# A change to a kernel

A Trainium2 kernel in raw Bass. Each change is traced through the code before it is run; then its result is given, and at the end why.

## The inputs

From the reference program:

~~~python
kernel_name = 'mk_rec_standalone_d1_rec_r8_16dac0'
~~~

The reference program's inputs, by name, type and shape:

~~~text
r_keys: float32 [512, 1024, 64]
r_queries: float32 [512, 64]
L0_rec_W_att: float32 [64, 64]
L0_rec_gru_Wx: float32 [64, 192]
L0_rec_gru_Wh: float32 [64, 192]
L0_rec_gru_b_in: float32 [192]
L0_rec_gru_b_rec: float32 [192]
L0_rec_agru_Wx: float32 [64, 128]
L0_rec_agru_Wh: float32 [64, 128]
L0_rec_agru_b: float32 [128]
~~~

## The kernel

This version passes the check below. Parts that the changes do not touch are left out, as marked.

~~~python
from contextlib import ExitStack
import concourse.bass as bass
from concourse import mybir
F32 = mybir.dt.float32
BF16 = mybir.dt.bfloat16
ALU = mybir.AluOpType
ACT = mybir.ActivationFunctionType
AX_X = mybir.AxisListType.X
P = 128
CHUNK = 4
BODY = 2 * CHUNK
def recurrent_attention_kernel(nc, keys_t, queries_t, weight_columns, bias_columns, agru_b_row, out):
    n_chunks, _, chunk_cols = keys_t.shape
    U = weight_columns.shape[0]
    COLS = chunk_cols // CHUNK
    T = n_chunks * CHUNK
    GC = COLS // 2
    GROUPS = (0, 1)
    HALVES = P // U
    TM = T // P
    BM = HALVES * COLS // P
    assert HALVES == 2 and GC == P and T % BODY == 0
    BODIES = T // BODY
    ROW0 = BODY
    PAIRS = 32 // BODY
    outs_dram = nc.dram_tensor("gru_outputs", (BODIES, 2, P, CHUNK, COLS), F32).ap()
    logits_dram = nc.dram_tensor("logits", (T + ROW0, HALVES, COLS), F32).ap()
    attn_dram = nc.dram_tensor("attention", (HALVES, T, COLS), F32).ap()
# ... lines 29 to 31 left out
    with ExitStack() as ctx:
        def sb(name, shape, dtype=F32):
            return ctx.enter_context(nc.sbuf_tensor(name, shape, dtype))
        def bank(name):
            return ctx.enter_context(nc.psum_tensor(name, [P, 512], F32))
        def sem(name):
            return ctx.enter_context(nc.semaphore(name))
        def sems(name):
            return [sem(f"{name}_{'ab'[g]}") for g in GROUPS]
        PARTS = ((0, slice(0, GC // 2)), (1, slice(GC // 2, GC)))
        def part_sems(name):
            return [[sem(f"{name}_{'ab'[g]}{part}") for part, _ in PARTS] for g in GROUPS]
        def parity_sems(name):
            return [[sem(f"{name}_{'ab'[g]}_{('even', 'odd')[parity]}") for parity in range(2)] for g in GROUPS]
        weights = sb("weights", [P, 11, U])
        GX_Z, GX_R, GX_H, GH_Z, GH_R, GH_H, AX_R, AX_C, AH_R, AH_C, ATT = range(11)
        BIASES = 6
        B_R, B_Z, B_RH, B_XH, B_AR, B_AC = range(BIASES)
# ... lines 50 to 71 left out
        attn = sb("attn", [P, 2, CHUNK, COLS])
        attn_rest = sb("attn_rest", [P, 2, COLS])
        a_new = sb("a_new", [P, 2, COLS])
        a_kept = sb("a_kept", [P, 2, COLS])
        state = sb("state", [P, 2, COLS])
        r_bank = [bank(f"r_bank_{'ab'[g]}") for g in GROUPS]
        z_bank = [bank(f"z_bank_{'ab'[g]}") for g in GROUPS]
        c_bank = [bank(f"c_bank_{'ab'[g]}") for g in GROUPS]
# ... lines 80 to 85 left out
        x_loaded = [sem("x_loaded_0"), sem("x_loaded_1")]
        x_used = sem("x_used")
        h_ready, r_summed, rh_summed, z_summed = sems("h_ready"), sems("r_summed"), sems("rh_summed"), sems("z_summed")
        xr_summed, xz_summed, xh_summed = sems("xr_summed"), sems("xz_summed"), sems("xh_summed")
        z_ready, zr_ready = sems("z_ready"), sems("z_rest_ready")
        gated_ready, cand_ready, new_ready = part_sems("gated_ready"), part_sems("cand_ready"), part_sems("new_ready")
# ... lines 92 to 100 left out
        a_loaded = [sem("a_loaded_0"), sem("a_loaded_1")]
        axr_summed, axc_summed, ar_summed, rc_summed = (
            sems(name) for name in ("axr_summed", "axc_summed", "ar_summed", "rc_summed"))
        rest_ready = sem("rest_ready")
        agated_ready, acand_ready = sems("agated_ready"), sems("acand_ready")
        r_ready, ar_ready, anew_ready = parity_sems("r_ready"), parity_sems("ar_ready"), parity_sems("anew_ready")
        s_ready, akept_ready = sems("s_ready"), sems("akept_ready")
        out_stored, table_loaded = sem("out_stored"), sem("table_loaded")
        FIRST, HALF = BODY + 1, BODY // 2
        def seen_by_pe(s, g):
            return s + 2 if g == 0 else (s + 1 if s else FIRST)
        def by_parity(s):
            return s % BODY // 2 + 1
        ANEW = [s // 2 + 1 + s % 2 for s in range(BODY)]
        def gcols(g):
            return slice(g * GC, (g + 1) * GC)
        def hid_part(g):
            return c_bank[g][:, 0:GC]
        def inp_part(g):
            return c_bank[g][:, GC:2 * GC]
        def lanes(half):
            return slice(half * U, (half + 1) * U)
        def h_at(s):
            s = s % BODY
            return h[:, s // CHUNK, s % CHUNK, :]
        def x_at(s):
            s = s % BODY
            return x[:, s // CHUNK, s % CHUNK, :]
        def attn_at(s):
            return attn[:, s // CHUNK, s % CHUNK, :]
        N_WEIGHT_DMAS = HALVES + 1
        N_TURN = TM * BM
        PER_COPY = 4
        N_COPY = N_TURN // PER_COPY
        assert TM == 2 * PER_COPY and BM == 4
        def turn_bank(n):
            return (r_bank + z_bank)[n % 4]
        block = ctx.enter_context(nc.Block())
        @block.sync
        def _(sp):
            def load_x(dram, k, b):
                for half in range(HALVES):
                    rows = lanes(half)
                    src = (dram[k, b, rows] if isinstance(k, int)
                           else dram[bass.ds(k, 1), b, rows].rearrange("a p s c -> (a p) s c"))
                    sp.dma_start(x[lanes(1 - half), b], src).then_inc(x_loaded[b], 16)
            def store_outs(k, b):
                for g in GROUPS:
                    if isinstance(k, int) and b == 1:
                        sp.wait_ge(h_last[g], 1)
                    else:
                        sp.wait_ge(z_summed[g], k * BODY + (CHUNK * (b + 1) + 2))
                dst = (outs_dram[k, b] if isinstance(k, int)
                       else outs_dram[bass.ds(k, 1), b].rearrange("a p s c -> (a p) s c"))
                sp.dma_start(dst, h[:, b]).then_inc(outs_stored[b], 16)
            def store_logits(k):
                sp.wait_ge(logits_copied, k * BODY + BODY)
                for half in range(HALVES):
                    dst = (logit_bodies[k, half] if isinstance(k, int)
                           else logit_bodies[bass.ds(k, 1), half].rearrange("a i c -> (a i) c"))
                    sp.dma_start(dst, logit_rows[half * U:half * U + BODY, :]).then_inc(logits_stored, 16)
            def load_attn(k, b):
                for half in range(HALVES):
                    src = (attn_bodies[k, b, half].rearrange("(a s) c -> a s c", a=1) if isinstance(k, int)
                           else attn_bodies[bass.ds(k, 1), b, half])
                    sp.dma_start(attn[lanes(half), b],
                                 src.broadcast_to((U, CHUNK, COLS))).then_inc(a_loaded[b], 16)
            with nc.allow_non_contiguous_dma("biases of one column each"):
                sp.dma_start(bias_raw[:], bias_columns.rearrange("(a u) n -> a n u", a=1)).then_inc(bias_raw_loaded, 16)
# ... lines 170 to 183 left out
            with sp.Fori(0, BODIES - 1) as k:
                for b in range(2):
                    sp.wait_ge(x_used, k * BODY + CHUNK * (b + 1))
                    load_x(keys, k + 1, b)
                    if b == 0:
                        store_logits(k)
                    store_outs(k, b)
            sp.wait_ge(x_loaded[0], 32 * BODIES)
            sp.sem_inc(x_loaded[0], 32)
            def load_rows(m0, m1, part):
                for half in range(HALVES):
                    sp.dma_start(time_rows[:, m0:m1, half * COLS:(half + 1) * COLS],
                                 logits_dram[ROW0 + m0 * P:ROW0 + m1 * P, half].rearrange("(m p) c -> p m c", p=P)
                                 ).then_inc(rows_loaded[part], 16)
            EARLY = (ROW0 + (TM - 1) * P) // BODY
# ... lines 199 to 203 left out
            store_logits(BODIES)
            sp.wait_ge(logits_stored, 32 * (BODIES + 2))
            load_rows(TM - 1, TM, 1)
            for b in range(2):
                sp.wait_ge(outs_stored[b], 16 * (BODIES + 1))
            sp.wait_ge(x_used, T)
            sp.wait_ge(x_last, 1)
            for b in range(2):
# ... lines 212 to 220 left out
                load_attn(0, b)
            sp.wait_ge(attn_stored[1], 16 * HALVES)
            with sp.Fori(0, BODIES - 1) as k:
                for b in range(2):
                    sp.wait_ge(x_used, k * BODY + (T + CHUNK * (b + 1)))
                    load_x(outs_dram, k + 1, b)
                    for g in GROUPS:
                        sp.wait_ge(s_ready[g], k * BODY + (CHUNK * (b + 1) + 1))
                    sp.wait_ge(rest_ready, k * BODY + (CHUNK * (b + 1) + 1))
                    load_attn(k + 1, b)
            for loaded, count in ((x_loaded[0], 2 * BODIES + 1), (a_loaded[0], BODIES)):
                sp.wait_ge(loaded, 32 * count)
                sp.sem_inc(loaded, 32)
            for g in GROUPS:
                sp.wait_ge(s_ready[g], T + 1)
            sp.dma_start(out, state[:, (T - 1) % 2, :]).then_inc(out_stored, 16)
            sp.wait_ge(out_stored, 16)
        @block.gpsimd
        def _(pool):
            nc.gpsimd.memset(ident[:], 0.0).then_inc(id_zeroed, 1)
            pool.wait_ge(id_zeroed, 1)
            nc.gpsimd.affine_select(out=ident[:], in_=ident[:], compare_op=ALU.not_equal, fill=1.0, base=0,
                                    pattern=[[-1, P]], channel_multiplier=1).then_inc(id_ready, 1)
            for g in GROUPS:
                pool.sem_inc(kept_ready[g], 1)
                pool.sem_inc(prod_ready[g], 1)
                nc.gpsimd.memset(a_kept[:, 1, gcols(g)], 0.0).then_inc(akept_ready[g], 1)
            pool.wait_ge(qw_ready, 1)
            def product(s, g):
                nc.gpsimd.tensor_tensor(prod[:, (s - 1) % BODY, gcols(g)], h_at(s - 1)[:, gcols(g)], qw[:, gcols(g)],
                                        ALU.mult).then_inc(prod_ready[g], 1)
            with pool.Fori(0, T, BODY) as t0:
                for s in range(BODY):
                    due = t0 + (s + 2)
                    if s % 4 == 0:
                        summed = t0 + (s + 5)
                    for g in GROUPS:
                        pool.wait_ge(z_ready[g], due)
                        nc.gpsimd.tensor_tensor(kept[:, g], z_gate[:, g], h_at(s - 1)[:, gcols(g)],
                                                ALU.mult).then_inc(kept_ready[g], 1)
                        if g == 0 and s % 4 == 0:
                            pool.wait_ge(logits_summed, summed)
                        product(s, g)
            for g in GROUPS:
                pool.wait_ge(h_last[g], 1)
                product(BODY, g)
            with pool.Fori(0, T, BODY) as t0:
                for s in range(BODY):
                    done, due = t0 + (s + 1), t0 + (s + 2)
                    for g in GROUPS:
                        pool.wait_ge(s_ready[g], done)
                        if g == 0:
                            pool.wait_ge(rest_ready, due)
                        nc.gpsimd.tensor_tensor(a_kept[:, s % 2, gcols(g)], attn_rest[:, s % 2, gcols(g)],
                                                state[:, (s - 1) % 2, gcols(g)], ALU.mult).then_inc(akept_ready[g], 1)
        @block.scalar
        def _(act):
            for g in GROUPS:
                act.sem_inc(z_ready[g], 1)
                act.sem_inc(zr_ready[g], FIRST)
            act.sem_inc(r_ready[1][1], HALF)
            act.sem_inc(ar_ready[1][1], HALF)
            act.sem_inc(rest_ready, 1)
            act.wait_ge(consts_ready, 3)
            nc.scalar.activation(r_gate[:, 0, 0:1], prod[:, BODY - 2, 0:1], ACT.Sigmoid).then_inc(table_loaded, 1)
            act.wait_ge(table_loaded, 1)
            def copy_logits(t0):
                act.wait_ge(logits_summed, t0 + (BODY + 2))
                act.wait_ge(logits_stored, t0 * PAIRS + 32)
                nc.scalar.activation(logit_rows[:], logit_bank[:, 0:COLS], ACT.Copy).then_inc(logits_copied, BODY)
            with act.Fori(0, T, BODY) as t0:
                for s in range(BODY):
                    if s == 2:
                        copy_logits(t0)
                    due = t0 + (s + 2)
                    for g in GROUPS:
                        act.wait_ge(r_summed[g], due)
                        nc.scalar.activation(r_gate[:, g], r_bank[g][:, 0:GC], ACT.Sigmoid).then_inc(r_ready[g][s % 2], 1)
                        act.wait_ge(z_summed[g], due)
                        nc.scalar.activation(z_gate[:, g], z_bank[g][:, 0:GC], ACT.Sigmoid).then_inc(z_ready[g], 1)
                        nc.scalar.activation(z_rest[:, g], z_bank[g][:, 0:GC], ACT.Sigmoid,
                                             scale=-1.0).then_inc(zr_ready[g], 1)
            copy_logits(T)
            for m in range(BM):
                act.wait_ge(stat_ready, m + 1)
                nc.scalar.activation(batch_rows[:, m], batch_rows[:, m], ACT.Exp, bias=softmax_stat[:, 1, m:m + 1],
                                     accum_out=softmax_stat[:, 2, m:m + 1]).then_inc(exp_ready, 1)
            nc.scalar.activation(r_gate[:, 0, 0:1], prod[:, BODY - 2, 0:1], ACT.Sigmoid).then_inc(table_loaded, 1)
            act.wait_ge(table_loaded, 2)
            for m in range(BM):
                act.wait_ge(back, 2 * m + 2)
                nc.scalar.activation(time_rows[:, PER_COPY:, m * P:(m + 1) * P],
                                     turn_bank(2 * m + 1)[:].rearrange("p (k c) -> p k c", k=PER_COPY),
                                     ACT.Copy).then_inc(back_copied_late, 1)
            def rest(s):
                nc.scalar.activation(attn_rest[:, s % 2], attn_at(s % BODY), ACT.Copy, bias=1.0,
                                     scale=-1.0).then_inc(rest_ready, 1)
            act.wait_ge(a_loaded[0], 32)
            rest(0)
            with act.Fori(0, T, BODY) as t0:
                for s in range(BODY):
                    done, due = t0 + (s + 1), t0 + (s + 2)
                    for g in GROUPS:
                        act.wait_ge(ar_summed[g], due)
                        nc.scalar.activation(r_gate[:, g], r_bank[g][:, 0:GC], ACT.Sigmoid).then_inc(ar_ready[g][s % 2], 1)
                        if g == 0:
                            act.wait_ge(akept_ready[1], done)
                            if (s + 1) % CHUNK == 0:
                                act.wait_ge(a_loaded[(s + 1) // CHUNK % 2], t0 * PAIRS + 32 * (1 + (s + 1) // BODY))
                            rest(s + 1)
        @block.vector
        def _(dve):
            nc.vector.memset(bias_w[:], 0.0).then_inc(split_done, 1)
            nc.vector.memset(ones[:], 1.0).then_inc(consts_ready, 1)
            nc.vector.memset(row_sum[:], 0.0).then_inc(sel_zeroed, 1)
            nc.vector.memset(prod[:, BODY - 2], 0.0).then_inc(consts_ready, 1)
            dve.wait_ge(sel_zeroed, 1)
# ... lines 338 to 350 left out
            nc.vector.tensor_tensor(bias_left[:, 1], bias_left[:, 0], bias_part[:, 1], ALU.subtract).then_inc(split_done, 1)
            dve.wait_ge(split_done, 6)
            nc.vector.tensor_copy(bias_part[:, 2], bias_left[:, 1]).then_inc(split_done, 1)
            dve.wait_ge(qw_summed, 1)
            nc.vector.tensor_copy(qw[:], logit_bank[:, 0:COLS]).then_inc(qw_ready, 1)
            for g in GROUPS:
                for q in (*gated_ready[g], cand_ready[g][0], *new_ready[g], agated_ready[g]):
                    dve.sem_inc(q, 1)
                for q in (cand_ready[g][1], acand_ready[g]):
                    dve.sem_inc(q, FIRST)
                nc.vector.memset(h_at(-1)[:, gcols(g)], 0.0).then_inc(h_ready[g], 1)
                nc.vector.memset(a_new[:, 1, gcols(g)], 0.0).then_inc(anew_ready[g][1], 1)
                dve.sem_inc(anew_ready[g][1], HALF)
                if g == 1:
                    dve.sem_inc(anew_ready[g][0], HALF)
            nc.vector.memset(state[:, 1, gcols(0)], 0.0).then_inc(s_ready[0], 1)
            def vec_parts(g):
                return vec_bank[:, g * GC:(g + 1) * GC], vec_bank[:, (2 + g) * GC:(3 + g) * GC]
            def gru_gated(due, s, g):
                dve.wait_ge(rh_summed[g], due)
                dve.wait_ge(r_ready[g][s % 2], by_parity(s))
                for part, c in PARTS:
                    nc.vector.tensor_tensor(gated[:, g, c], hid_part(g)[:, c], r_gate[:, g, c],
                                            ALU.mult).then_inc(gated_ready[g][part], 1)
            def gru_cand(due, s, g):
                cand, _ = vec_parts(g)
                for part, c in PARTS:
                    dve.wait_ge(gated_ready[g][part], due)
                    nc.vector.tensor_tensor(cand[:, c], inp_part(g)[:, c], gated[:, g, c],
                                            ALU.add).then_inc(cand_ready[g][part], 1)
            def gru_new(due, s, g):
                cand, new = vec_parts(g)
                for part, c in PARTS:
                    dve.wait_ge(cand_ready[g][part], (due, s % BODY + 2)[part])
                    if part == 0:
                        dve.wait_ge(zr_ready[g], s % BODY + 2)
                    nc.vector.scalar_tensor_tensor(new[:, c], cand[:, c], 0.0, z_rest[:, g, c],
                                                   ALU.max, ALU.mult).then_inc(new_ready[g][part], 1)
            def gru_h(due, stored, s, g):
                _, new = vec_parts(g)
                for part, c in PARTS:
                    dve.wait_ge(new_ready[g][part], due)
                    if part == 0:
                        dve.wait_ge(kept_ready[g], due)
                        if g == 0 and s % CHUNK == 0:
                            dve.wait_ge(outs_stored[s // CHUNK % 2], stored)
                    last = nc.vector.tensor_tensor(h_at(s)[:, gcols(g)][:, c], new[:, c], kept[:, g, c], ALU.add)
                last.then_inc(h_ready[g], 1)
            for s in range(T):
                for g in GROUPS:
# ... lines 401 to 404 left out
            for n in range(N_COPY):
# ... lines 406 to 409 left out
                if part == 1:
# ... lines 411 to 413 left out
                    nc.vector.tensor_scalar(softmax_stat[:, 1, m:m + 1], softmax_stat[:, 0, m:m + 1], -1.0, None,
                                            ALU.mult).then_inc(stat_ready, 1)
            for m in range(BM):
                dve.wait_ge(exp_ready, m + 1)
                nc.vector.reciprocal(softmax_stat[:, 3, m:m + 1], softmax_stat[:, 2, m:m + 1]).then_inc(stat_ready, 1)
                dve.wait_ge(stat_ready, BM + m + 1)
                nc.vector.tensor_scalar(batch_rows[:, m], batch_rows[:, m], softmax_stat[:, 3, m:m + 1], None,
                                        ALU.mult).then_inc(probs_ready, 1)
            for m in range(BM):
                dve.wait_ge(back, 2 * m + 1)
                nc.vector.tensor_copy(time_rows[:, 0:PER_COPY, m * P:(m + 1) * P],
                                      turn_bank(2 * m)[:].rearrange("p (k c) -> p k c", k=PER_COPY)
                                      ).then_inc(back_copied, 1)
            def agru_gated(due, s, g):
                dve.wait_ge(ar_ready[g][s % 2], by_parity(s))
                dve.wait_ge(rc_summed[g], due)
                nc.vector.tensor_tensor(gated[:, g], hid_part(g), r_gate[:, g], ALU.mult).then_inc(agated_ready[g], 1)
            def agru_cand(due, s, g):
                cand, _ = vec_parts(g)
                dve.wait_ge(agated_ready[g], due)
                dve.wait_ge(axc_summed[g], due)
                nc.vector.tensor_tensor(cand, z_bank[g][:, 0:GC], gated[:, g], ALU.add).then_inc(acand_ready[g], 1)
            def agru_new(due, pairs, s, g):
                cand, _ = vec_parts(g)
                dve.wait_ge(acand_ready[g], s % BODY + 2)
                if g == 0 and s % CHUNK == 0:
                    dve.wait_ge(a_loaded[s // CHUNK % 2], pairs)
                nc.vector.scalar_tensor_tensor(a_new[:, s % 2, gcols(g)], cand, 0.0, attn_at(s % BODY)[:, gcols(g)],
                                               ALU.max, ALU.mult).then_inc(anew_ready[g][s % 2], 1)
            def agru_sum(done, s, g):
                dve.wait_ge(akept_ready[g], done)
                dve.wait_ge(anew_ready[g][s % 2], ANEW[s % BODY])
                nc.vector.tensor_tensor(state[:, s % 2, gcols(g)], a_new[:, s % 2, gcols(g)],
                                        a_kept[:, s % 2, gcols(g)], ALU.add).then_inc(s_ready[g], 1)
            for s in range(T):
                loaded = 32 * (s // BODY + 1)
                agru_gated(s + 2, s, 0)
                agru_sum(s + 1, s - 1, 1)
                agru_cand(s + 2, s, 0)
                agru_new(s + 2, loaded, s, 0)
                agru_gated(s + 2, s, 1)
                agru_sum(s + 2, s, 0)
                agru_cand(s + 2, s, 1)
                agru_new(s + 2, loaded, s, 1)
            agru_sum(T + 1, T - 1, 1)
        @block.tensor
        def _(pe):
            def own(dst, w, moving, start, stop):
                for half in range(HALVES):
                    last = nc.tensor.matmul(dst[lanes(half)], weights[lanes(half), w], moving[lanes(half)],
                                            start=start, stop=stop, skip_group_check=True)
                return last
            def from_x(dst, w, moving, start, then=None):
                for half in range(HALVES):
                    if half == 1 and then:
                        pe.wait_ge(*then)
                    last = nc.tensor.matmul(dst[lanes(half)], weights[lanes(1 - half), w], moving[lanes(1 - half)],
                                            start=start, stop=False, skip_group_check=True)
                return last
            def add_bias(dst, part, stop=False, taken=None):
                for half in range(HALVES):
                    last = nc.tensor.matmul(dst[lanes(half)], bias_w[lanes(1 - half), part], ones[lanes(1 - half)],
                                            start=False, stop=stop, skip_group_check=True)
                    if half == 0 and taken:
                        last.then_inc(*taken)
                return last
            def alone():
                pe.wait_ge(consts_ready, 3)
            counts = [pe.alloc_register(f"pe_count_{i}") for i in range(4)]
            pe.wait_ge(w_loaded, 16 * N_WEIGHT_DMAS)
            own(logit_bank[:, 0:COLS], ATT, q_t[:], True, True).then_inc(qw_summed, 1)
            for g in GROUPS:
                for q in (r_summed[g], rh_summed[g], z_summed[g], ar_summed[g], rc_summed[g], axc_summed[g]):
# ... lines 487 to 490 left out
            pe.wait_ge(bias_loaded, 16 * 3 * HALVES)
            def gru_x_r(g, s, first_taken=None, taken=None):
                last = from_x(r_bank[g][:, 0:GC], GX_R, x_at(s)[:, gcols(g)], True)
                if first_taken:
                    last.then_inc(*first_taken)
                add_bias(r_bank[g][:, 0:GC], B_R, taken=taken).then_inc(xr_summed[g], 1)
            def gru_x_z(g, s, first_taken=None, taken=None):
                last = from_x(z_bank[g][:, 0:GC], GX_Z, x_at(s)[:, gcols(g)], True)
                if first_taken:
                    last.then_inc(*first_taken)
                add_bias(z_bank[g][:, 0:GC], B_Z, taken=taken).then_inc(xz_summed[g], 1)
            def gru_x_h(g, s, then=None, used=None, first_taken=None, taken=None):
                from_x(inp_part(g), GX_H, x_at(s)[:, gcols(g)], True, then)
                last = add_bias(inp_part(g), B_XH, taken=used)
                if first_taken:
                    last.then_inc(*first_taken)
                add_bias(hid_part(g), B_RH, taken=taken).then_inc(xh_summed[g], 1)
            def logit(i, g, last):
                for half in range(HALVES):
                    mm = nc.tensor.matmul(logit_bank[lanes(half), gcols(g)],
                                          row_sum[lanes(half), BODY - 1 - i:BODY - 1 - i + U],
                                          prod[lanes(half), i, gcols(g)],
                                          start=(i == 0 and g == 0), stop=last, skip_group_check=True)
                return mm
            pe.wait_ge(x_loaded[0], 32)
            gru_x_r(0, 0)
            gru_x_z(0, 0)
            gru_x_h(0, 0)
            pe.wait_ge(xr_summed[0], 1)
            for g in GROUPS:
                for q in (zr_ready[g], cand_ready[g][1], acand_ready[g]):
                    pe.wait_ge(q, FIRST)
                pe.wait_ge(anew_ready[g][1], HALF + 1)
            for q in (anew_ready[1][0], r_ready[1][1], ar_ready[1][1]):
                pe.wait_ge(q, HALF)
            copied, loads = counts[:2]
            pe.reg_mov(copied, BODY)
            pe.reg_mov(loads, 32)
            with pe.Fori(0, T, BODY):
                for s in range(BODY):
                    for g in GROUPS:
# ... lines 532 to 534 left out
                        pe.wait_ge(h_ready[g], s + 1)
                        own(r_bank[g][:, 0:GC], GH_R, hs, False, True).then_inc(r_summed[g], 1)
                        pe.wait_ge(r_ready[o][(n - 1) % 2], by_parity(n - 1))
                        if g == 1 and n % CHUNK == 0:
                            pe.wait_ge(x_loaded[n // CHUNK % 2], loads)
                        gru_x_r(o, n, (zr_ready[g], -BODY) if first else (h_ready[g], -BODY) if final else None,
                                (cand_ready[g][1], -BODY) if first else None)
                        if g == 1 and n == CHUNK:
                            pe.reg_add(loads, loads, 32)
                        pe.wait_ge(xz_summed[g], s + 1)
                        own(z_bank[g][:, 0:GC], GH_Z, hs, False, True).then_inc(z_summed[g], 1)
                        pe.wait_ge(xh_summed[g], s + 1)
                        own(hid_part(g), GH_H, hs, False, True).then_inc(rh_summed[g], 1)
                        pe.wait_ge(zr_ready[o], seen_by_pe(s, o))
                        gru_x_z(o, n, (xz_summed[g], -BODY) if final else None, (xh_summed[g], -BODY) if final else None)
                        pe.wait_ge(prod_ready[g], s + 1)
# ... lines 551 to 557 left out
                        elif final:
                            mm.then_inc(prod_ready[g], -BODY)
                        pe.wait_ge(cand_ready[o][1], seen_by_pe(s, o))
                        seen = (r_ready[o][(n - 1) % 2], -HALF) if (n - 1) % BODY >= BODY - 2 else None
                        used = (x_used, CHUNK) if g == 0 and s % CHUNK == CHUNK - 1 else None
# ... lines 563 to 576 left out
            for g in GROUPS:
                pe.wait_ge(zr_ready[g], FIRST)
            for n in range(N_COPY):
                part, m = n // BM, n % BM
# ... lines 581 to 584 left out
                for k in range(PER_COPY):
                    last = nc.tensor.transpose(turn_bank(n)[:, k * P:(k + 1) * P],
                                               time_rows[:, part * PER_COPY + k, m * P:(m + 1) * P], ident[:])
                last.then_inc(turned, 1)
            for n in range(N_COPY):
                m, part = n // 2, n % 2
# ... lines 591 to 593 left out
                for k in range(PER_COPY):
                    last = nc.tensor.transpose(turn_bank(n)[:, k * P:(k + 1) * P],
                                               batch_rows[:, m, (part * PER_COPY + k) * P:(part * PER_COPY + k + 1) * P],
                                               ident[:])
                last.then_inc(back, 1)
            pe.wait_ge(back_copied, BM)
            pe.wait_ge(back_copied_late, BM)
            def agru_x_r(g, s, first_taken=None):
                last = from_x(r_bank[g][:, 0:GC], AX_R, x_at(s)[:, gcols(g)], True)
                if first_taken:
                    last.then_inc(*first_taken)
                add_bias(r_bank[g][:, 0:GC], B_AR).then_inc(axr_summed[g], 1)
            def agru_x_c(g, s, used=None, taken=None):
                last = from_x(z_bank[g][:, 0:GC], AX_C, x_at(s)[:, gcols(g)], True)
                if used:
                    last.then_inc(*used)
                add_bias(z_bank[g][:, 0:GC], B_AC, True, taken).then_inc(axc_summed[g], 1)
            def from_kept(g, s):
                return a_kept[:, (s - 1) % 2, gcols(g)]
            pe.wait_ge(x_loaded[0], 32 * (BODIES + 2))
            agru_x_r(0, 0)
            agru_x_c(0, 0)
            pe.wait_ge(akept_ready[0], 1)
            own(c_bank[0][:, 0:GC], AH_C, from_kept(0, 0), True, False)
            pe.wait_ge(axr_summed[0], 1)
            own(r_bank[0][:, 0:GC], AH_R, from_kept(0, 0), False, False)
            count, loads = counts[:2], counts[2:]
            def agru_state(g, s, n):
                ns = a_new[:, (s - 1) % 2, gcols(g)]
                o = 1 - g
                pe.wait_ge(anew_ready[g][(s - 1) % 2], ANEW[s - 1])
                own(r_bank[g][:, 0:GC], AH_R, ns, False, True).then_inc(ar_summed[g], 1)
                pe.wait_ge(ar_ready[o][(n - 1) % 2], by_parity(n - 1))
                if g == 1 and n % CHUNK == 0:
                    b = n // CHUNK % 2
                    pe.wait_ge(x_loaded[b], loads[b])
                    pe.reg_add(loads[b], loads[b], 32)
                agru_x_r(o, n, (acand_ready[g], -BODY) if s == 0 else None)
                own(hid_part(g), AH_C, ns, False, True).then_inc(rc_summed[g], 1)
            def agru_ahead(g, s, n):
                o = 1 - g
                alone()
                pe.wait_ge(agated_ready[o], count[n % 2])
                pe.wait_ge(akept_ready[o], count[n % 2])
                last = own(hid_part(o), AH_C, from_kept(o, n), True, False)
                seen = (n - 2) % BODY
                if seen in (BODY - 2, BODY - 1):
                    last.then_inc(anew_ready[o][seen % 2], -HALF)
                pe.wait_ge(axr_summed[o], n + 1)
                last = own(r_bank[o][:, 0:GC], AH_R, from_kept(o, n), False, False)
                if (n - 1) % BODY >= BODY - 2:
                    last.then_inc(ar_ready[o][(n - 1) % 2], -HALF)
                pe.wait_ge(acand_ready[o], seen_by_pe(s, o))
                agru_x_c(o, n, (x_used, CHUNK) if g == 0 and s % CHUNK == CHUNK - 1 else None,
                         (axr_summed[o], -BODY) if s == BODY - 1 else None)
            pe.reg_mov(count[0], 1)
            pe.reg_mov(loads[1], 32 * (BODIES + 1))
            pe.reg_mov(loads[0], 32 * (BODIES + 3))
            agru_state(0, 0, 0)
            with pe.Fori(0, T, BODY):
                for s in range(BODY):
                    agru_ahead(0, s, s)
                    pe.reg_add(count[(s + 1) % 2], count[s % 2], 1)
                    agru_state(1, s, s + 1)
                    agru_ahead(1, s, s + 1)
                    agru_state(0, (s + 1) % BODY, s + 1 if s < BODY - 1 else 0)
def kernel(r_keys, r_queries, L0_rec_W_att, L0_rec_gru_Wx, L0_rec_gru_Wh, L0_rec_gru_b_in, L0_rec_gru_b_rec,
           L0_rec_agru_Wx, L0_rec_agru_Wh, L0_rec_agru_b):
    import numpy as np
    import concourse.bacc as bacc
    from concourse.bass_utils import run_bass_kernel_spmd
    B, T, E = r_keys.shape
    half = B // 2
    keys = np.asarray(r_keys).reshape(2, half, T // CHUNK, CHUNK, E)
    arrays = {
        "keys_t": keys.transpose(2, 0, 4, 3, 1).reshape(T // CHUNK, 2 * E, CHUNK * half),
        "queries_t": np.asarray(r_queries).reshape(2, half, -1).transpose(0, 2, 1).reshape(-1, half),
        "weight_columns": np.concatenate([np.asarray(w) for w in (
            L0_rec_gru_Wx, L0_rec_gru_Wh, L0_rec_agru_Wx, L0_rec_agru_Wh, np.asarray(L0_rec_W_att).T)], axis=1),
        "bias_columns": np.concatenate([np.asarray(b).reshape(-1, E) for b in (
            L0_rec_gru_b_in, L0_rec_gru_b_rec, L0_rec_agru_b)]).T,
        "agru_b_row": np.tile(np.asarray(L0_rec_agru_b).reshape(1, 2, 1, E), (1, 1, 2, 1)).reshape(1, 2, 2 * E),
    }
    arrays = {k: np.ascontiguousarray(v) for k, v in arrays.items()}
    nc = bacc.Bacc("TRN2", target_bir_lowering=False, num_devices=1)
    args = [nc.dram_tensor(f"in_{k}", v.shape, F32, kind="ExternalInput").ap() for k, v in arrays.items()]
    out = nc.dram_tensor("out_state", (2 * E, half), F32, kind="ExternalOutput").ap()
    recurrent_attention_kernel(nc, *args, out)
    r = run_bass_kernel_spmd(nc, [{f"in_{k}": v for k, v in arrays.items()}], core_ids=[0])
    state = r.results[0]["out_state"]
    return np.ascontiguousarray(state.reshape(2, E, half).transpose(0, 2, 1).reshape(B, E))
~~~

## The check

Each version is built for the chip and then run in the instruction-level simulator with its race detector on. The run must end, and the outputs must be finite and agree with the reference within bounds. A version can fail by a data race, a semaphore race, a deadlock, NaN or inf, wrong values, a read of memory that it has not written, or a refusal by the build. The simulator fills memory that was never written with NaN and refuses most reads of bytes that still belong to an earlier tile. The race detector takes semaphore waits and drains, with what follows from them, as order. Queue order serves between TensorE's matmuls and transposes, except in the row-tile case below; on another engine it does not order a compute instruction's write after an earlier compute instruction's read, whatever the distance. It also counts as data races, when nothing orders them, two engines on one PSUM bank and 32-partition quadrant, reads included; two matmuls from different row tiles of one tiling mode into one bank and quadrant; and two Pool instructions in which different Q7 cores both read or both write the same 16 partitions, the cores being counted from each operand's start partition. A wait on an engine's compute instruction covers its earlier compute instructions. Most reads of SBUF or PSUM bytes last written under another tensor's name are refused, padding included.

## Change 1, to the kernel above

~~~diff
--- before.py
+++ after.py
@@ -224,15 +224,14 @@
                 for b in range(2):
                     sp.wait_ge(x_used, k * BODY + (T + CHUNK * (b + 1)))
                     load_x(outs_dram, k + 1, b)
-                    for g in GROUPS:
-                        sp.wait_ge(s_ready[g], k * BODY + (CHUNK * (b + 1) + 1))
                     sp.wait_ge(rest_ready, k * BODY + (CHUNK * (b + 1) + 1))
+                    sp.wait_ge(s_ready[1], k * BODY + (CHUNK * (b + 1) + 1))
                     load_attn(k + 1, b)
             for loaded, count in ((x_loaded[0], 2 * BODIES + 1), (a_loaded[0], BODIES)):
                 sp.wait_ge(loaded, 32 * count)
                 sp.sem_inc(loaded, 32)
-            for g in GROUPS:
-                sp.wait_ge(s_ready[g], T + 1)
+            sp.wait_ge(acand_ready[1], T + 1)
+            sp.wait_ge(s_ready[1], T + 1)
             sp.dma_start(out, state[:, (T - 1) % 2, :]).then_inc(out_stored, 16)
             sp.wait_ge(out_stored, 16)
         @block.gpsimd
@@ -244,7 +243,9 @@
             for g in GROUPS:
                 pool.sem_inc(kept_ready[g], 1)
                 pool.sem_inc(prod_ready[g], 1)
-                nc.gpsimd.memset(a_kept[:, 1, gcols(g)], 0.0).then_inc(akept_ready[g], 1)
+                for parity in (1, 0):
+                    nc.gpsimd.memset(a_kept[:, parity, gcols(g)], 0.0).then_inc(akept_ready[g], 1)
+            nc.gpsimd.memset(state[:, 1, gcols(1)], 0.0).then_inc(s_ready[1], 1)
             pool.wait_ge(qw_ready, 1)
             def product(s, g):
                 nc.gpsimd.tensor_tensor(prod[:, (s - 1) % BODY, gcols(g)], h_at(s - 1)[:, gcols(g)], qw[:, gcols(g)],
@@ -264,22 +265,27 @@
             for g in GROUPS:
                 pool.wait_ge(h_last[g], 1)
                 product(BODY, g)
+            def next_kept(s, g):
+                nc.gpsimd.tensor_tensor(a_kept[:, (s + 1) % 2, gcols(g)], attn_rest[:, (s + 1) % 2, gcols(g)],
+                                        state[:, s % 2, gcols(g)], ALU.mult).then_inc(akept_ready[g], 1)
             with pool.Fori(0, T, BODY) as t0:
                 for s in range(BODY):
-                    done, due = t0 + (s + 1), t0 + (s + 2)
-                    for g in GROUPS:
-                        pool.wait_ge(s_ready[g], done)
-                        if g == 0:
-                            pool.wait_ge(rest_ready, due)
-                        nc.gpsimd.tensor_tensor(a_kept[:, s % 2, gcols(g)], attn_rest[:, s % 2, gcols(g)],
-                                                state[:, (s - 1) % 2, gcols(g)], ALU.mult).then_inc(akept_ready[g], 1)
+                    due = t0 + (s + 2)
+                    pool.wait_ge(acand_ready[1], due)
+                    pool.wait_ge(rest_ready, due)
+                    next_kept(s, 0)
+                    pool.wait_ge(anew_ready[1][s % 2], ANEW[s])
+                    pool.wait_ge(akept_ready[1], due)
+                    nc.gpsimd.tensor_tensor(state[:, s % 2, gcols(1)], a_new[:, s % 2, gcols(1)],
+                                            a_kept[:, s % 2, gcols(1)], ALU.add).then_inc(s_ready[1], 1)
+                    pool.wait_ge(s_ready[1], due)
+                    next_kept(s, 1)
         @block.scalar
         def _(act):
             for g in GROUPS:
                 act.sem_inc(z_ready[g], 1)
                 act.sem_inc(zr_ready[g], FIRST)
             act.sem_inc(r_ready[1][1], HALF)
-            act.sem_inc(ar_ready[1][1], HALF)
             act.sem_inc(rest_ready, 1)
             act.wait_ge(consts_ready, 3)
             nc.scalar.activation(r_gate[:, 0, 0:1], prod[:, BODY - 2, 0:1], ACT.Sigmoid).then_inc(table_loaded, 1)
@@ -315,8 +321,6 @@
             def rest(s):
                 nc.scalar.activation(attn_rest[:, s % 2], attn_at(s % BODY), ACT.Copy, bias=1.0,
                                      scale=-1.0).then_inc(rest_ready, 1)
-            act.wait_ge(a_loaded[0], 32)
-            rest(0)
             with act.Fori(0, T, BODY) as t0:
                 for s in range(BODY):
                     done, due = t0 + (s + 1), t0 + (s + 2)
@@ -354,15 +358,12 @@
             dve.wait_ge(qw_summed, 1)
             nc.vector.tensor_copy(qw[:], logit_bank[:, 0:COLS]).then_inc(qw_ready, 1)
             for g in GROUPS:
-                for q in (*gated_ready[g], cand_ready[g][0], *new_ready[g], agated_ready[g]):
+                for q in (*gated_ready[g], cand_ready[g][0], *new_ready[g], agated_ready[g], acand_ready[g]):
                     dve.sem_inc(q, 1)
-                for q in (cand_ready[g][1], acand_ready[g]):
-                    dve.sem_inc(q, FIRST)
+                dve.sem_inc(cand_ready[g][1], FIRST)
                 nc.vector.memset(h_at(-1)[:, gcols(g)], 0.0).then_inc(h_ready[g], 1)
                 nc.vector.memset(a_new[:, 1, gcols(g)], 0.0).then_inc(anew_ready[g][1], 1)
                 dve.sem_inc(anew_ready[g][1], HALF)
-                if g == 1:
-                    dve.sem_inc(anew_ready[g][0], HALF)
             nc.vector.memset(state[:, 1, gcols(0)], 0.0).then_inc(s_ready[0], 1)
             def vec_parts(g):
                 return vec_bank[:, g * GC:(g + 1) * GC], vec_bank[:, (2 + g) * GC:(3 + g) * GC]
@@ -435,33 +436,33 @@
                 nc.vector.tensor_tensor(cand, z_bank[g][:, 0:GC], gated[:, g], ALU.add).then_inc(acand_ready[g], 1)
             def agru_new(due, pairs, s, g):
                 cand, _ = vec_parts(g)
-                dve.wait_ge(acand_ready[g], s % BODY + 2)
+                dve.wait_ge(acand_ready[g], s + 2)
                 if g == 0 and s % CHUNK == 0:
                     dve.wait_ge(a_loaded[s // CHUNK % 2], pairs)
                 nc.vector.scalar_tensor_tensor(a_new[:, s % 2, gcols(g)], cand, 0.0, attn_at(s % BODY)[:, gcols(g)],
                                                ALU.max, ALU.mult).then_inc(anew_ready[g][s % 2], 1)
-            def agru_sum(done, s, g):
-                dve.wait_ge(akept_ready[g], done)
-                dve.wait_ge(anew_ready[g][s % 2], ANEW[s % BODY])
-                nc.vector.tensor_tensor(state[:, s % 2, gcols(g)], a_new[:, s % 2, gcols(g)],
-                                        a_kept[:, s % 2, gcols(g)], ALU.add).then_inc(s_ready[g], 1)
+            def agru_sum(due, s):
+                dve.wait_ge(akept_ready[0], due)
+                dve.wait_ge(anew_ready[0][s % 2], ANEW[s % BODY])
+                nc.vector.tensor_tensor(state[:, s % 2, gcols(0)], a_new[:, s % 2, gcols(0)],
+                                        a_kept[:, s % 2, gcols(0)], ALU.add).then_inc(s_ready[0], 1)
             for s in range(T):
                 loaded = 32 * (s // BODY + 1)
                 agru_gated(s + 2, s, 0)
-                agru_sum(s + 1, s - 1, 1)
                 agru_cand(s + 2, s, 0)
                 agru_new(s + 2, loaded, s, 0)
                 agru_gated(s + 2, s, 1)
-                agru_sum(s + 2, s, 0)
+                agru_sum(s + 2, s)
                 agru_cand(s + 2, s, 1)
                 agru_new(s + 2, loaded, s, 1)
-            agru_sum(T + 1, T - 1, 1)
         @block.tensor
         def _(pe):
-            def own(dst, w, moving, start, stop):
+            def own(dst, w, moving, start, stop, *taken):
                 for half in range(HALVES):
                     last = nc.tensor.matmul(dst[lanes(half)], weights[lanes(half), w], moving[lanes(half)],
                                             start=start, stop=stop, skip_group_check=True)
+                    if half < len(taken) and taken[half]:
+                        last.then_inc(*taken[half])
                 return last
             def from_x(dst, w, moving, start, then=None):
                 for half in range(HALVES):
@@ -518,11 +519,10 @@
             gru_x_h(0, 0)
             pe.wait_ge(xr_summed[0], 1)
             for g in GROUPS:
-                for q in (zr_ready[g], cand_ready[g][1], acand_ready[g]):
+                for q in (zr_ready[g], cand_ready[g][1]):
                     pe.wait_ge(q, FIRST)
                 pe.wait_ge(anew_ready[g][1], HALF + 1)
-            for q in (anew_ready[1][0], r_ready[1][1], ar_ready[1][1]):
-                pe.wait_ge(q, HALF)
+            pe.wait_ge(r_ready[1][1], HALF)
             copied, loads = counts[:2]
             pe.reg_mov(copied, BODY)
             pe.reg_mov(loads, 32)
@@ -598,65 +598,77 @@
                 last.then_inc(back, 1)
             pe.wait_ge(back_copied, BM)
             pe.wait_ge(back_copied_late, BM)
-            def agru_x_r(g, s, first_taken=None):
-                last = from_x(r_bank[g][:, 0:GC], AX_R, x_at(s)[:, gcols(g)], True)
-                if first_taken:
-                    last.then_inc(*first_taken)
+            def agru_x_r(g, n):
+                from_x(r_bank[g][:, 0:GC], AX_R, x_at(n)[:, gcols(g)], True)
                 add_bias(r_bank[g][:, 0:GC], B_AR).then_inc(axr_summed[g], 1)
-            def agru_x_c(g, s, used=None, taken=None):
-                last = from_x(z_bank[g][:, 0:GC], AX_C, x_at(s)[:, gcols(g)], True)
+            def agru_x_c(g, n, used=None, taken=None):
+                last = from_x(z_bank[g][:, 0:GC], AX_C, x_at(n)[:, gcols(g)], True)
                 if used:
                     last.then_inc(*used)
                 add_bias(z_bank[g][:, 0:GC], B_AC, True, taken).then_inc(axc_summed[g], 1)
-            def from_kept(g, s):
-                return a_kept[:, (s - 1) % 2, gcols(g)]
-            pe.wait_ge(x_loaded[0], 32 * (BODIES + 2))
-            agru_x_r(0, 0)
-            agru_x_c(0, 0)
-            pe.wait_ge(akept_ready[0], 1)
-            own(c_bank[0][:, 0:GC], AH_C, from_kept(0, 0), True, False)
-            pe.wait_ge(axr_summed[0], 1)
-            own(r_bank[0][:, 0:GC], AH_R, from_kept(0, 0), False, False)
-            count, loads = counts[:2], counts[2:]
-            def agru_state(g, s, n):
-                ns = a_new[:, (s - 1) % 2, gcols(g)]
-                o = 1 - g
-                pe.wait_ge(anew_ready[g][(s - 1) % 2], ANEW[s - 1])
-                own(r_bank[g][:, 0:GC], AH_R, ns, False, True).then_inc(ar_summed[g], 1)
-                pe.wait_ge(ar_ready[o][(n - 1) % 2], by_parity(n - 1))
-                if g == 1 and n % CHUNK == 0:
+            def a_cols(t, s, g):
+                return t[:, s % 2, gcols(g)]
+            def half_taken(q, s):
+                return (q[s % 2], -HALF) if s % BODY >= BODY - 2 else None
+            def first_r(s, taken=None):
+                pe.wait_ge(axr_summed[0], s + 2)
+                own(r_bank[0][:, 0:GC], AH_R, a_cols(a_kept, s, 0), False, False, None, taken)
+            def first_new(s):
+                pe.wait_ge(anew_ready[0][s % 2], ANEW[s])
+                own(r_bank[0][:, 0:GC], AH_R, a_cols(a_new, s, 0), False, True).then_inc(ar_summed[0], 1)
+                agru_x_c(0, s + 1, None, half_taken(ar_ready[0], s))
+            def second_r(s, taken=None):
+                pe.wait_ge(axr_summed[1], s + 2)
+                own(r_bank[1][:, 0:GC], AH_R, a_cols(a_kept, s, 1), False, False,
+                    half_taken(anew_ready[1], s - 1), taken)
+            def first_sum(s):
+                pe.wait_ge(s_ready[0], s + 2)
+                own(hid_part(0), AH_C, a_cols(state, s, 0), True, True).then_inc(rc_summed[0], 1)
+                own(hid_part(1), AH_C, a_cols(a_kept, s, 1), True, False,
+                    half_taken(anew_ready[0], s), half_taken(ar_ready[1], s))
+            def second_new(s, n, m):
+                pe.wait_ge(anew_ready[1][s % 2], ANEW[s])
+                own(r_bank[1][:, 0:GC], AH_R, a_cols(a_new, s, 1), False, True).then_inc(ar_summed[1], 1)
+                pe.wait_ge(ar_ready[0][(n - 1) % 2], by_parity(n - 1))
+                if n % CHUNK == 0:
                     b = n // CHUNK % 2
                     pe.wait_ge(x_loaded[b], loads[b])
                     pe.reg_add(loads[b], loads[b], 32)
-                agru_x_r(o, n, (acand_ready[g], -BODY) if s == 0 else None)
-                own(hid_part(g), AH_C, ns, False, True).then_inc(rc_summed[g], 1)
-            def agru_ahead(g, s, n):
-                o = 1 - g
-                alone()
-                pe.wait_ge(agated_ready[o], count[n % 2])
-                pe.wait_ge(akept_ready[o], count[n % 2])
-                last = own(hid_part(o), AH_C, from_kept(o, n), True, False)
-                seen = (n - 2) % BODY
-                if seen in (BODY - 2, BODY - 1):
-                    last.then_inc(anew_ready[o][seen % 2], -HALF)
-                pe.wait_ge(axr_summed[o], n + 1)
-                last = own(r_bank[o][:, 0:GC], AH_R, from_kept(o, n), False, False)
-                if (n - 1) % BODY >= BODY - 2:
-                    last.then_inc(ar_ready[o][(n - 1) % 2], -HALF)
-                pe.wait_ge(acand_ready[o], seen_by_pe(s, o))
-                agru_x_c(o, n, (x_used, CHUNK) if g == 0 and s % CHUNK == CHUNK - 1 else None,
-                         (axr_summed[o], -BODY) if s == BODY - 1 else None)
-            pe.reg_mov(count[0], 1)
+                agru_x_r(0, n)
+                own(hid_part(1), AH_C, a_cols(a_new, s, 1), False, True,
+                    (s_ready[0], -BODY) if s == BODY - 1 and n > 1 else None).then_inc(rc_summed[1], 1)
+                agru_x_c(1, m, (x_used, CHUNK) if m % CHUNK == CHUNK - 1 else None)
+            count, loads = counts[:2], counts[2:]
+            pe.wait_ge(x_loaded[0], 32 * (BODIES + 2))
+            for g in GROUPS:
+                agru_x_r(g, 0)
+                pe.wait_ge(akept_ready[g], 1)
+                pe.wait_ge(axr_summed[g], 1)
+                own(r_bank[g][:, 0:GC], AH_R, a_cols(a_kept, 1, g), False, False)
+            pe.wait_ge(anew_ready[0][1], ANEW[BODY - 1])
+            own(r_bank[0][:, 0:GC], AH_R, a_cols(a_new, 1, 0), False, True).then_inc(ar_summed[0], 1)
+            agru_x_c(0, 0)
+            pe.wait_ge(s_ready[0], 1)
+            own(hid_part(0), AH_C, a_cols(state, 1, 0), True, True).then_inc(rc_summed[0], 1)
+            own(hid_part(1), AH_C, a_cols(a_kept, 1, 1), True, False, (anew_ready[0][1], -HALF))
+            pe.reg_mov(count[0], 2)
             pe.reg_mov(loads[1], 32 * (BODIES + 1))
             pe.reg_mov(loads[0], 32 * (BODIES + 3))
-            agru_state(0, 0, 0)
+            second_new(BODY - 1, 1, 0)
             with pe.Fori(0, T, BODY):
                 for s in range(BODY):
-                    agru_ahead(0, s, s)
+                    final = s == BODY - 1
+                    alone()
+                    pe.wait_ge(akept_ready[0], count[s % 2])
+                    first_r(s, (axr_summed[0], -BODY) if final else None)
+                    pe.wait_ge(ar_ready[1][s % 2], by_parity(s))
+                    agru_x_r(1, s + 1)
+                    first_new(s)
+                    pe.wait_ge(akept_ready[1], count[s % 2])
                     pe.reg_add(count[(s + 1) % 2], count[s % 2], 1)
-                    agru_state(1, s, s + 1)
-                    agru_ahead(1, s, s + 1)
-                    agru_state(0, (s + 1) % BODY, s + 1 if s < BODY - 1 else 0)
+                    second_r(s, (axr_summed[1], -BODY) if final else None)
+                    first_sum(s)
+                    second_new(s, s + 2, s + 1)
 def kernel(r_keys, r_queries, L0_rec_W_att, L0_rec_gru_Wx, L0_rec_gru_Wh, L0_rec_gru_b_in, L0_rec_gru_b_rec,
            L0_rec_agru_Wx, L0_rec_agru_Wh, L0_rec_agru_b):
     import numpy as np
~~~

### Trace

1. Hunks in order.
 - SP: the wait on `s_ready[0]` before `load_attn` goes; the final store waits on `acand_ready[1]` and `s_ready[1]`.
 - Pool setup: `a_kept` memset in both parities, `state[:, 1, gcols(1)]` memset.
 - Pool loop: `next_kept(s, g)` writes `a_kept` for s+1, and Pool now sums `state` of group 1.
 - Scalar: `ar_ready[1][1]` loses its HALF preset; `act.wait_ge(a_loaded[0], 32)` and `rest(0)` go.
 - Vector: `acand_ready` starts at 1 and counts to T+1, `anew_ready[1][0]` loses its preset, `agru_sum` handles group 0 only.
 - PE: `own` takes `*taken`; the setup waits shrink; the second phase is rebuilt over `r_bank`, `z_bank`, `c_bank`, `a_kept`, `a_new` and `state`.
 Sizes: U=64, COLS=256, GC=128, T=1024, BODY=8, HALF=4, FIRST=9, ANEW=[1,2,2,3,3,4,4,5].

2. SP. Does `s_ready[1] >= ...` cover the group 0 readers of attn? The group 1 sum of step s follows Pool's `acand_ready[1] >= s+2`. On Vector, `agru_cand(s,1)` comes after `agru_new(s,0)`, and a wait covers the engine's earlier instructions. The group 1 `agru_new` is covered by `anew_ready[1]`. The scalar reader is covered by `rest_ready`. At the end, `acand_ready[1]` reaches 1+1024 = T+1, which also covers `agru_sum(T-1)`. Both halves of `state` are complete before the store.

3. Pool counts. Two memsets give `akept_ready[g]` = 2, and `next_kept(s,g)` makes it s+3. A sum at s waits for s+2, so `a_kept(s)` is present: 2 at s=0 (the zero memset), 6 at s=4, 1025 at s=1023. Step 0 uses zeros in slot 0, which is right since the prior state is zero, so `rest(0)` has no remaining reader. `next_kept(0)` reads `attn_rest` slot 1 and waits `rest_ready >= 2`, which is preset 1 plus `rest(1)`. The Pool tensor_tensor operands are all SBUF, and legal.

4. Scalar. Which wait now orders `rest(1)` after the first load of attn? At loop s=0, g=0 the sequence is `act.wait_ge(ar_summed[g], due)` with due=2, the Sigmoid, `act.wait_ge(akept_ready[1], done)` with done=1, then the test `(s + 1) % CHUNK == 0`, false since 1 % 4 = 1, then `rest(s + 1)`. That reads `attn_at(1)`, which is `attn[:, 0, 1, :]`, bytes that `load_attn(0, 0)` writes by DMA. The first scalar wait on `a_loaded` in the loop comes at s=3, for chunk 1.

5. Could the order be inherited? `akept_ready[1] >= 1` is met by Pool's setup memset, long before. `ar_summed[0] >= 2` is met by PE's prelude matmul. Before it PE waits `back_copied`, `back_copied_late`, `x_loaded[0] >= 32 * (BODIES + 2)`, `akept_ready[g] >= 1`, `axr_summed[g] >= 1` and `anew_ready[0][1] >= 5`. The last is HALF plus the memset's 1. The starting increment of `ar_summed` is in left-out lines; had it been absent, the old loop's due=2 would not have matched one prelude increment either.

6. Do any of those imply `a_loaded[0] >= 32`? `x_loaded[0]` counts loads of x, not of attn. The Trainium skill's DMA page says DMAs are not ordered among themselves and that only the full completion count shows data has landed, and the x loads counted here are issued before `load_attn(0, 0)`, so they say nothing of that attn load. Vector does wait `a_loaded[0] >= 32` in `agru_new` at s=0, but its first increment that the scalar engine could see feeds `first_new(0)`, giving `ar_summed[0]` = 3, needed only at s=1. The g=1 wait `ar_summed[1] >= 2` comes after `rest(1)`, and its prelude `second_new(7, 1, 0)` does not use Vector's second-phase results anyway. Nothing printed orders the read after the DMA write.

7. Timing. The attention must be stored to DRAM and reloaded, each DMA with about 2 µs fixed cost, while PE's prelude needs only the last turn-back copies and a few small matmuls. The read can well occur before the data land; then it is a read of never-written bytes of `attn`. `attn` has no other printed writer. The unordered pair exists whichever comes first.

8. PE banks, briefly. `agru_x_r(1, s+1)` follows `ar_ready[1][s % 2]`, so the Sigmoid has read r_bank[1]. `agru_x_c(0, s+1)` follows `anew_ready[0]`, which follows the cand read of z_bank[0]. `first_sum(s)` starts hid_part(1) after `s_ready[0] >= s+2`; Vector issues that sum after `agru_gated(s,1)`, the last reader of c_bank[1]. These close.

9. PE takes. `anew_ready[1][1]` starts at 5 and falls to 1 at `second_r(0)`; Pool wants 2 at s=1 and 5 at s=7. The next take, at step 8, follows `akept_ready[1] >= 10`, which follows Pool's wait. `anew_ready[1][0]` runs 0 to 4 and is taken at `second_r(7)`. `s_ready[0]` reaches 9 at s=7 and drops to 1. `ar_ready[1]` reaches 4 in each parity and is taken in `first_r`'s successor `second_r`/`first_sum`.

10. Correction to step 9: the takes of `ar_ready[1]` sit only in `first_sum`, at s=6 and 7; Vector's `agru_gated(s,1)` has already waited there, since `s_ready[0]` comes from a later sum. The counts stay consistent.

11. Weighing: the recurrence order and the counters appear sound. The removed `act.wait_ge(a_loaded[0], 32)` guarded more than `rest(0)`: it also covered `rest(1)` to `rest(3)`. The forecast is a data race between the scalar read of attn chunk 0 and the SP load. NaN or an unwritten read is the same fault under another name, ranked below it.

Verdict before the run: it fails with a data race (chance of passing: 7 in 100).

### Result

The version read memory that it had not written, or went out of bounds.

~~~text
RuntimeError: Attempt to read data for sbuf tensor attn (id: 29) accessed memory that's uninitialized
~~~

## Trying a fix

Steps 4 and 6 found this fault: the refused read of `attn` (id: 29) is the one in `rest(1)`, left without an order after `load_attn(0, 0)`. The repair has to give Scalar back `act.wait_ge(a_loaded[0], 32)` before its loop; the call `rest(0)` can stay removed.

~~~diff
--- before.py
+++ after.py
@@ -322,4 +322,5 @@
                 nc.scalar.activation(attn_rest[:, s % 2], attn_at(s % BODY), ACT.Copy, bias=1.0,
                                      scale=-1.0).then_inc(rest_ready, 1)
+            act.wait_ge(a_loaded[0], 32)
             with act.Fori(0, T, BODY) as t0:
                 for s in range(BODY):
~~~

The full count of 32 covers both half loads of chunk 0, so `rest(1)` to `rest(3)` read landed bytes; the wait at s=3 covers chunk 1. The next increments of `a_loaded[0]` follow `rest_ready >= 5`, hence this wait, so it adds no semaphore race. `rest_ready` still reaches s+2 at step s, and both first loads precede the SP loop, so no deadlock appears. The remaining risk is a second fault in the rebuilt PE and Pool phase that the refusal hid. Chance of passing: 88 in 100.

The patched version deadlocked.

~~~text
DeadlockException: Deadlock detected!
simulate(): machine quiescent with 37 timeline(s) still parked — deadlock:
  core 0 I-58611: parked on DeviceAcquire { device: Engine { engine: PE, component: WAIT_STAGE }, role: OTHER, parts: DeviceParts { mask: 65535, mode: 0 } }
  core 0 I-58611: parked on SemWait { wait: SyncWait { sync_type: semaphore, id: 187, ant_name: Some("ar_ready_a_even"), wait_mode: sem_ge_imm, wait_value: Some(1), wait_reg: None }, receive_overhead_ns: 29 }
  core 0 I-58612: parked on DeviceAcquire { device: Engine { engine: PE, component: WAIT_STAGE }, role: OTHER, parts: DeviceParts { mask: 65535, mode: 0 } }
  core 0 I-58613: parked on DeviceAcquire { device: Engine { engine: PE, component: WAIT_STAGE }, role: OTHER, parts: DeviceParts { mask: 65535, mode: 0 } }
[cut]
~~~

### A second try, on top of the first

The unwritten read is gone; a deadlock it hid now shows. The message, cut, names PE waiting for `ar_ready_a_even` >= 1. The change's `second_new(s, s + 2, s + 1)` waits for group 0's Sigmoid of step s+1. In the last body at s=7, n=9 asks for `by_parity(8)` = 1. `first_new(6)` took 4 from that semaphore, and Scalar's loop ends at step T-1, so the Sigmoid of step T never comes. Earlier bodies get it from the next body. A repair can supply this last increment, once `first_new` has finished on `r_bank[0]`, since `agru_x_r` follows there from other row tiles. Scalar can wait for `ar_summed[0]` >= T+2 after its loop and increment; weakening PE's wait would lose the order in every body. No other PE wait of that step asks for step T.

~~~diff
--- before.py
+++ after.py
@@ -334,4 +334,6 @@
                                 act.wait_ge(a_loaded[(s + 1) // CHUNK % 2], t0 * PAIRS + 32 * (1 + (s + 1) // BODY))
                             rest(s + 1)
+            act.wait_ge(ar_summed[0], T + 2)
+            act.sem_inc(ar_ready[0][0], 1)
         @block.vector
         def _(dve):
~~~

`ar_summed[0]` likely starts at 1; the prelude and 1024 calls of `first_new` bring it to T+2. That last one precedes the blocked wait, so Scalar can increment and PE can end. The increment follows the take of 4 in `first_new(6)`, so it cannot be swallowed early, and the chain orders the two row tiles on `r_bank[0]`. The remaining risks are the left-out starting count and a race report that the deadlock hid. Chance of passing: 84 in 100.

The patched version passed the check.

The run confirms both patches together; each rests on its own message, and the patched version was not run on a chip. It cures both faults and, apart from the restored wait on `a_loaded[0]`, gives up no part of the change. The second try left the start of `ar_summed[0]`, in left-out lines, at a likely 1. "No other PE wait of that step asks for step T" is false: `first_r` and `second_r` wait for step T's `axr_summed`, which PE supplies itself.

## Why change 1 failed

By the Trainium skill's DMA page, only the full completion count shows that data has landed; the deleted wait gave that order. A chip has no such check, so it could use stale bytes. A wait in a loop's last trip also needs a producer that runs that far. Before the change, PE's last trip asked for group 1's Sigmoid of step T-1, which Scalar does run.

The trace in hindsight. Steps 4 to 6 found the first fault, and step 7 even predicted the never-written read. Step 11 then ranked that below a data race as "the same fault under another name". The check lists the two separately, and step 7's own argument, that attention must go through DRAM while the PE prelude is short, pointed to an early read of unwritten memory.

Step 7 also omitted that the prelude waits on `x_loaded[0]` for `32 * (BODIES + 2)`, itself a DMA wait. Step 11 lists `rest(2)` and `rest(3)` with `rest(1)`, but without the deleted wait only `rest(1)` is exposed: `ar_summed[0]` reaches 3 only after `first_new(0)`, which follows `agru_new(0, 0)` and its `a_loaded[0]` wait.

No step ran the last PE trip, in which `second_new(7, 9, 8)` needs a Sigmoid that Scalar's loop does not reach. The first try's run deadlocked there, so step 11's "the recurrence order and the counters appear sound" is false. The first try named a hidden fault in the rebuilt PE and Pool phase as its risk, but did not run that trip either.

To carry over. When a prologue call is removed along with its DMA wait, check which later reads relied on that wait, and if nothing delays the first of them past the load and nothing wrote those bytes before, expect an unwritten read as the first report. Where a loop works one step ahead, run its last trip against the producer's final count.
